# A change to a kernel

A Trainium2 kernel in raw Bass. Each change is traced through the code before it is run; then its result is given, and at the end why.

## The inputs

From the reference program:

~~~python
kernel_name = 'mk_rec_standalone_d1_rec_r8_0aeb01'
~~~

The reference program's inputs, by name, type and shape:

~~~text
r_group: int32 [512, 48]
L0_rec_person_embed: float32 [12501, 256]
L0_rec_first_embed: float32 [12500, 1]
L0_rec_p: float32 [256]
L0_rec_W1: float32 [256, 30]
L0_rec_b1: float32 [30]
L0_rec_W2: float32 [30, 1]
L0_rec_b2: float32 [1]
~~~

## The kernel

This version passes the check below. Lines that stand in the diff are not repeated here, as marked.

~~~python
import concourse.bass as bass
from concourse import mybir
from contextlib import ExitStack
def group_scores_program(nc, r_group, table, p, w1, b1, w2, b2, sum_rows, gate_rows, out):
    F32, I32 = mybir.dt.float32, mybir.dt.int32
    ALU, ACT, AX = mybir.AluOpType, mybir.ActivationFunctionType, mybir.AxisListType
    P = 128
    B, G = r_group.shape
    PERSONS, WIDTH = table.shape
    D = WIDTH - 2
    FIRSTS = PERSONS - 1
# ... lines 12 to 23 stand in the diff
    U = CH * QB
    SEGS = 3
    SEG = PAIRS // SEGS
    OB = 2 * QB
    GT = OB * G // P
    STEP_QUADS = 4
    STEP_B = STEP_QUADS * QB
    STEPS = B // STEP_B
    HALF_TILE = P // 2
    TILE_ROWS = B * G // P
    SOON = 2 * GT
# ... lines 35 to 48 stand in the diff
            return ctx.enter_context(nc.sbuf_tensor(name, shape, dt))
        def psum(name, shape):
            return ctx.enter_context(nc.psum_tensor(name, shape, F32))
        def sem(name):
            return ctx.enter_context(nc.semaphore(name))
        ident = sb("ident", [P, P])
# ... lines 55 to 61 stand in the diff
        raw_soon = sb("raw_soon", [P, SOON], I32)
        soon = sb("soon", [P, SOON])
        soon_neg = sb("soon_neg", [P, SOON])
        soon_idx = sb("soon_idx", [P, SOON], I32)
        raw_rows = sb("raw_rows", [IH, 2, P], I32)
        rows_in = sb("rows_in", [IH, 2, P])
        rows_neg = sb("rows_neg", [IH, 2, P])
        rows_of_persons = sb("rows_of_persons", [IH, 2, P])
        person_idx = sb("person_idx", [P, TILE_ROWS], I32)
        from_end = sb("from_end", [P, TILE_ROWS], I32)
        firsts_table = sb("firsts_table", [P, TILE_ROWS, 2])
        firsts = sb("firsts", [P, TILE_ROWS])
        group_of = sb("group_of", [P, GT, P])
        oct_of = sb("oct_of", [P, OCTS_BLOCK])
# ... lines 76 to 94 stand in the diff
        s_soon_idx, s_rows_ready, s_rowsT, s_idx = sem("s_soon_idx"), sem("s_rows_ready"), sem("s_rowsT"), sem("s_idx")
        s_gath_even = [sem("s_gath_even0"), sem("s_gath_even1")]
        s_gath_odd = [sem("s_gath_odd0"), sem("s_gath_odd1")]
        s_tabled = sem("s_tabled")
        s_firsts, s_by_oct = sem("s_firsts"), sem("s_by_oct")
        s_masks = sem("s_masks")
        s_members = sem("s_members")
        s_ringed = sem("s_ringed")
        s_first_seg = sem("s_first_seg")
        s_edve = sem("s_edve")
        s_eact = sem("s_eact")
# ... lines 106 to 125 stand in the diff
        def rows_of(slot, k0, nk):
            return pairs[:, slot, :, :, (k0 - 1) * RN:(k0 - 1 + nk) * RN].rearrange("p c b (k i) -> p (c b) k i", i=RN)
        def steps(eng, body):
            body(0)
            with eng.Fori(1, STEPS - 1) as n:
                body(n)
            body(STEPS - 1)
        def is_first(n):
            return isinstance(n, int) and n == 0
        def is_last(n):
            return isinstance(n, int) and n == STEPS - 1
        def quads_to(n, q):
            return STEP_QUADS * n + q + 1
        def rows_dve(n, q):
# ... lines 140 to 147 stand in the diff
            @block.sync
            def _(sp):
                flat = r_group.rearrange("b i -> (b i)")
                sp.dma_start(raw_soon[:, :], flat[0:SOON * P].rearrange("(j r) -> r j", r=P),
                             allow_slow_non_contiguous=True).then_inc(s_soon, 16)
                sp.dma_start(raw_rows[:, :, :], flat.rearrange("(h n r) -> n h r", h=2, r=P)).then_inc(s_rows, 16)
                sp.wait_ge(s_zero, 1)
                sp.dma_start(weights[:, :, 1:1 + HID], w1.rearrange("(c p) h -> p c h", p=P)).then_inc(s_const, 16)
                sp.dma_start(weights[:, :, 0:1], p.rearrange("(c p a) -> p c a", p=P, a=1),
# ... lines 157 to 198 stand in the diff
                sp.wait_ge(s_out, 16)
            @block.gpsimd
            def _(pool):
                def gather(o, tiles, done):
                    for j in tiles:
                        tile = GT * o + j
                        idx = (soon_idx if tile < SOON else person_idx)[:, tile:tile + 1]
                        nc.gpsimd.indirect_dma_start(
                            gathered[:, o % 2, j, :], None, table[:, :],
                            bass.IndirectOffsetOnAxis(ap=idx, axis=0)).then_inc(done[o % 2], 16)
                def gather_even(o):
                    gather(o, range(GT - 1), s_gath_even)
                def gather_odd(o):
                    gather(o, (GT - 1,), s_gath_odd)
                def multiply(n, q):
                    quad = STEP_QUADS * n + q
                    pool.wait_ge(s_ringed, quad + 1)
                    if quad >= 2:
# ... lines 217 to 227 stand in the diff
                                        base=0, pattern=[[-1, P]], channel_multiplier=1).then_inc(s_ident, 1)
                pool.wait_ge(s_soon_idx, 1)
# ... lines 230 to 241 stand in the diff
                nc.gpsimd.affine_select(out=oct_of[:, :], in_=oct_of[:, :], compare_op=ALU.is_ge, fill=0.0, base=0,
                                        pattern=[[-OB, OCTS_BLOCK]], channel_multiplier=1).then_inc(s_ident0, 1)
                pool.wait_ge(s_ident0, 3)
                nc.gpsimd.affine_select(out=groups8, in_=groups8, compare_op=ALU.is_ge, fill=0.0, base=G - 1,
# ... lines 246 to 259 stand in the diff
                def link(ins):
                    chain[0] += 1
                    ins.then_inc(s_chain, 1)
                    dve.wait_ge(s_chain, chain[0])
                def person_rows(idx, rows, neg, raw):
                    nc.vector.tensor_scalar(neg, raw, 0.0, None, ALU.is_lt)
                    link(nc.vector.tensor_scalar(rows, raw, float(PERSONS - 1), float(-PERSONS), ALU.min, ALU.max))
# ... lines 267 to 273 stand in the diff
                dve.wait_ge(s_rows, 16)
                link(nc.vector.tensor_copy(rows_in[:, :, :], raw_rows[:, :, :]))
                person_rows(rows_of_persons[:, :, :], rows_of_persons[:, :, :], rows_neg[:, :, :],
# ... lines 277 to 284 stand in the diff
                dve.wait_ge(s_const, 16 * (2 * QB + 4))
                link(nc.vector.tensor_reduce(out=w2_sum[:, :], in_=w2_all[:, :], axis=AX.X, op=ALU.add))
                link(nc.vector.tensor_scalar(w2_sum[:, :], w2_sum[:, :], 0.25, None, ALU.mult))
                nc.vector.scalar_tensor_tensor(out=bias2[:, :], in0=bias2[:, :], scalar=0.5, in1=w2_sum[:, :],
# ... lines 289 to 295 stand in the diff
                        dve.wait_ge(s_ringed, quads_to(n, q))
                        if not (is_first(n) and q < 2):
                            dve.wait_ge(s_score, quads_to(n, q - 2))
# ... lines 299 to 305 stand in the diff
                link(nc.vector.tensor_copy(firsts[:, :], firsts_table[:, :, 0]))
                nc.vector.copy_predicated(firsts[:, :], from_end[:, :], firsts_table[:, :, 1]).then_inc(s_firsts, 1)
                def pooled(g, num, sums, weight):
                    dve.wait_ge(s_exp, g + 1)
                    link(nc.vector.tensor_tensor_reduce(out=sums, in0=sums, in1=weight, scale=1.0, scalar=0.0,
                                                        op0=ALU.mult, op1=ALU.add, accum_out=num))
                for g in range(FG - 1):
                    pooled(g, stat[:, NUM, g:g + 1], all_sums[:, g, :], all_gates[:, g, :])
# ... lines 314 to 333 stand in the diff
                def transpose_quad(q, octs):
                    slot = q // 2
                    if q % 2 == 0:
                        pe.wait_ge(s_gath_even[slot], 16 * (GT - 1) * octs)
                        parts = ((0, 0, P, 0), (1, 0, HALF_TILE, P))
                    else:
                        pe.wait_ge(s_gath_odd[slot], 16 * octs)
                        parts = ((2, 0, P, HALF_TILE), (1, HALF_TILE, P, 0))
                    for c in range(CH):
                        for j, p0, p1, col in parts:
                            last = nc.tensor.transpose(members[:, q % 2, c * QB * G + col:c * QB * G + col + p1 - p0],
                                                       gathered[p0:p1, slot, j, c * P:(c + 1) * P], ident[p0:p1, p0:p1])
                    last.then_inc(s_members, 1)
                pe.wait_ge(s_rows_ready, 1)
                for k, rows in enumerate((rows_of_persons, rows_neg)):
                    for h in range(2):
                        last = nc.tensor.transpose(members[:, 1, (2 * k + h) * IH:(2 * k + h + 1) * IH], rows[:, h, :],
                                                   ident[0:IH, 0:IH])
                last.then_inc(s_rowsT, 1)
                transpose_quad(0, 1)
# ... lines 354 to 413 stand in the diff
                def ring_quad(n, q):
                    act.wait_ge(s_members, quads_to(n, q))
                    if q % 2:
                        slot, o = q // 2, 2 * n + q // 2
                        nc.scalar.copy(firsts_table[:, bass.ds(GT * o, GT), :], gathered[:, slot, :, D:D + 2]).then_inc(s_tabled, 1)
                    if not is_first(n):
                        act.wait_ge(s_edve, quads_to(n - 1, q))
# ... lines 421 to 431 stand in the diff
                                last = nc.scalar.activation(pairs[:, q % 2, c, t, col:col + G - 1 - a],
                                                            ringed[:, q, u, a + 1:G], ACT.Copy,
                                                            scale=ringed[:, q, u, a:a + 1])
                        col += G - 1 - a
                    last.then_inc(s_eact, 1)
                for q in range(2):
                    ring_quad(0, q)
# ... lines 439 to 450 stand in the diff
                    for q in range(STEP_QUADS):
# ... lines 452 to 490 stand in the diff
    import concourse.bacc as _bacc
    from concourse import mybir as _mybir
    from concourse.bass_utils import run_bass_kernel_spmd as _run
    nc = _bacc.Bacc("TRN2", target_bir_lowering=False, num_devices=1)
    person, first = _np.asarray(inputs['L0_rec_person_embed']), _np.asarray(inputs['L0_rec_first_embed'])
    laid_out = {'r_group': inputs['r_group'],
                'table': _np.concatenate([person, _np.concatenate([first, first[-1:]]),
                                          _np.concatenate([first[:1], first])], axis=1)}
    for name in _INS[3:]:
        laid_out[name] = inputs[name]
    arrays, args = {}, []
    for name, value in laid_out.items():
        a = _np.ascontiguousarray(value)
        arrays[f"in_{name}_dram"] = a
        args.append(nc.dram_tensor(f"in_{name}_dram", a.shape, _mybir.dt.from_np(a.dtype), kind="ExternalInput").ap())
    groups, members = inputs['r_group'].shape
    scratch = (groups, members * (members - 1) // 2)
    for name in ("sum_rows", "gate_rows"):
        args.append(nc.dram_tensor(name, scratch, _mybir.dt.float32, kind="Internal").ap())
    args.append(nc.dram_tensor("out_0_dram", (groups,), _mybir.dt.float32, kind="ExternalOutput").ap())
    group_scores_program(nc, *args)
    r = _run(nc, [arrays], core_ids=[0])
    return r.results[0]["out_0_dram"]
~~~

## The check

Each version is built for the chip and then run in the instruction-level simulator with its race detector on. The run must end, and the outputs must be finite and agree with the reference within bounds. A version can fail by a data race, a semaphore race, a deadlock, NaN or inf, wrong values, a read of memory that it has not written, or a refusal by the build. The simulator fills memory that was never written with NaN and refuses most reads of bytes that still belong to an earlier tile. The race detector takes semaphore waits and drains, with what follows from them, as order. Queue order serves between TensorE's matmuls and transposes, except in the row-tile case below; on another engine it does not order a compute instruction's write after an earlier compute instruction's read, whatever the distance. It also counts as data races, when nothing orders them, two engines on one PSUM bank and 32-partition quadrant, reads included; two matmuls from different row tiles of one tiling mode into one bank and quadrant; and two Pool instructions in which different Q7 cores both read or both write the same 16 partitions, the cores being counted from each operand's start partition. A wait on an engine's compute instruction covers its earlier compute instructions. Most reads of SBUF or PSUM bytes last written under another tensor's name are refused, padding included.

## Change 1, to the kernel above

~~~diff
--- before.py
+++ after.py
@@ -12,12 +12,15 @@
     HID = w1.shape[1]
     CH = D // P
     PAIRS = G * (G - 1) // 2
+    XH = 0
     HEADS = 2
-    RN = G - HEADS
-    ROWS = RN // 2 - 1
-    HALF = RN // 2
+    LEAD = XH + HEADS
+    RN = G - LEAD
+    ROWS = (RN - 1) // 2
+    HALF = RN // 2 if RN % 2 == 0 else 0
     HALF_AT = ROWS * RN
     HEADS_AT = HALF_AT + HALF
+    X_AT = HEADS_AT + sum(G - 1 - XH - a for a in range(HEADS))
     RING = G + ROWS
     QB = 4
     CT = P // QB
@@ -35,14 +38,21 @@
     SMALL = 2.0 ** -60
     ROWS_FIRST = -(-SEG // RN)
     ROWS_DVE = (16, 17, 16, 17)
-    ROWS_DVE_LAST = (16, 16, 16, 16)
+    ROWS_DVE_LAST = (15, 15, 15, 15)
     GATE_STRIDE = CT // QB
+    PQ = 2
+    GATE_ROWS = max(SEGS, STEP_QUADS)
+    QUARTER = SEG // QB
+    TAIL = SEGS * CT
+    EARLY_STEP = STEPS - 5
     FG = B // P
     LATE = P - STEP_B
+    LAST_ORDER = (0, 2, 1)
     OCTS_BLOCK = P // OB
     IH = TILE_ROWS // 2
     assert D == CH * P and PAIRS == SEGS * SEG and SEG <= 512 and GT * P == OB * G and 2 * QB * G == 3 * P and 1 + HID <= CT
-    assert STEPS * STEP_B == B and TILE_ROWS == STEPS * 2 * GT and HEADS_AT + 2 * G - 3 == PAIRS
+    assert STEPS * STEP_B == B and TILE_ROWS == STEPS * 2 * GT and X_AT + sum(G - 1 - a for a in range(XH)) == PAIRS
+    assert GATE_ROWS <= GATE_STRIDE and STEP_QUADS == 2 * PQ and 2 * SEG <= X_AT and SEG + QUARTER <= 512
     assert ROWS_FIRST < min(ROWS_DVE + ROWS_DVE_LAST) and max(ROWS_DVE + ROWS_DVE_LAST) < ROWS
     with ExitStack() as ctx:
         def sb(name, shape, dt=F32):
@@ -55,7 +65,8 @@
         spread = sb("spread", [P, P])
         weights = sb("weights", [P, CH, CT])
         bias1 = sb("bias1", [P, 1])
-        gate_w = sb("gate_w", [P, CT])
+        w2_col = sb("w2_col", [P, 1])
+        gate_w = sb("gate_w", [P, GATE_ROWS, CT])
         bias2 = sb("bias2", [P, 1])
         w2_all = sb("w2_all", [P, HID])
         w2_sum = sb("w2_sum", [P, 1])
@@ -76,19 +87,23 @@
         firsts_octs = sb("firsts_octs", [P, FG, OCTS_BLOCK])
         gathered = sb("gathered", [P, 2, GT, D + 2])
         ringed = sb("ringed", [P, STEP_QUADS, U, RING])
-        pairs = sb("pairs", [P, 2, CH, QB, PAIRS])
+        pairs = sb("pairs", [P, 2, CH, QB, X_AT])
         hidden = sb("hidden", [P, STEP_QUADS, PAIRS])
-        gates = sb("gates", [P, PAIRS])
+        gates = sb("gates", [P, 2, PQ, QUARTER])
         all_sums = sb("all_sums", [P, FG, PAIRS])
         all_gates = sb("all_gates", [P, FG, PAIRS])
-        last_sums = sb("last_sums", [P, PAIRS])
+        last_gates = sb("last_gates", [TAIL, SEG])
+        last_sums = sb("last_sums", [TAIL, SEG])
         stat = sb("stat", [P, 5, FG])
-        DEN, RDEN, NUM, FIRST, TOTAL = range(5)
-        last_stat = sb("last_stat", [P, 3])
-        total_last = sb("total_last", [P, FG])
+        DEN, NUM, RDEN, FIRST, TOTAL = range(5)
+        last_stat = sb("last_stat", [TAIL, 2])
+        last_rden = sb("last_rden", [P, 1])
         result = sb("result", [FG, P])
         members = psum("members", [P, 2, 512])
         score = psum("score", [P, 2, SEGS, 512])
+        gates_of = score[:, 0, 0:PQ, SEG:SEG + QUARTER]
+        last_gates_of = members[0:TAIL, 0, P:P + SEG]
+        last_ratio = members[:, 1, 3 * P:3 * P + 2]
         s_soon, s_rows, s_const, s_w2 = sem("s_soon"), sem("s_rows"), sem("s_const"), sem("s_w2")
         s_zero, s_ident0, s_ident = sem("s_zero"), sem("s_ident0"), sem("s_ident")
         s_scaled = sem("s_scaled")
@@ -106,20 +121,19 @@
         s_epool = sem("s_epool")
         s_score = sem("s_score")
         s_read = sem("s_read")
-        s_gates = sem("s_gates")
-        s_gates_read = sem("s_gates_read")
         s_sumout = [sem(f"s_sumout{q}") for q in range(STEP_QUADS)]
-        s_gateout = sem("s_gateout")
+        s_gateout = [sem(f"s_gateout{h}") for h in range(2)]
         s_last_score = sem("s_last_score")
         s_last_hidden = sem("s_last_hidden")
         s_last_made = sem("s_last_made")
+        s_last_tanh = sem("s_last_tanh")
+        s_stat, s_last_stat, s_ratio = sem("s_stat"), sem("s_last_stat"), sem("s_ratio")
         s_early, s_late = sem("s_early"), sem("s_late")
         s_last_sums = sem("s_last_sums")
-        s_exp, s_total, s_last_total, s_totalT, s_res, s_chain, s_out = (sem("s_exp"), sem("s_total"), sem("s_last_total"),
-                                                                         sem("s_totalT"), sem("s_res"), sem("s_chain"),
-                                                                         sem("s_out"))
+        s_exp, s_total, s_totalT, s_res, s_chain, s_out = (sem("s_exp"), sem("s_total"), sem("s_totalT"), sem("s_res"),
+                                                           sem("s_chain"), sem("s_out"))
         def ring_from(q, k0, nk):
-            a = ringed[:, q, 0:1, HEADS + k0:HEADS + 1 + k0]
+            a = ringed[:, q, 0:1, LEAD + k0:LEAD + 1 + k0]
             return bass.AP(a.tensor, a.offset, [a.ap[0], [RING, U], [1, nk], [1, RN]])
         def repeated(ring, nk):
             return bass.AP(ring.tensor, ring.offset, [ring.ap[0], ring.ap[1], [0, nk], [1, RN]])
@@ -140,8 +154,12 @@
             return (ROWS_DVE_LAST if is_last(n) else ROWS_DVE)[q]
         def is_last_quad(n, q):
             return is_last(n) and q == STEP_QUADS - 1
-        def gate_set(n):
-            return 0 if is_last(n) else 1
+        def half_before(n, q):
+            if q == 0 and not is_first(n):
+                return n - 1, 1
+            if q == PQ and not is_last(n):
+                return n, 0
+            return None
         def beyond(n, q):
             return is_last(n) and q >= STEP_QUADS
         with nc.Block() as block:
@@ -157,42 +175,52 @@
                              allow_slow_non_contiguous=True).then_inc(s_const, 16)
                 for t in range(QB):
                     sp.dma_start(bias1[CT * t + 1:CT * t + 1 + HID, :], b1.rearrange("(h a) -> h a", a=1)).then_inc(s_const, 16)
-                    sp.dma_start(gate_w[CT * t + 1:CT * t + 1 + HID, GATE_STRIDE * t:GATE_STRIDE * t + 1],
-                                 w2).then_inc(s_const, 16)
+                    sp.dma_start(w2_col[CT * t + 1:CT * t + 1 + HID, :], w2).then_inc(s_const, 16)
                 sp.dma_start(bias2[:, :], b2.rearrange("(a n) -> a n", a=1).broadcast_to([P, 1])).then_inc(s_const, 16)
                 sp.dma_start(w2_all[:, :], w2.rearrange("h a -> a h").broadcast_to([P, HID])).then_inc(s_const, 16)
                 def fetch_early(steps_done, done, pieces):
-                    sp.wait_ge(s_gateout, 16 * steps_done)
+                    for s in s_gateout:
+                        sp.wait_ge(s, 16 * PQ * SEGS * steps_done)
                     for s in s_sumout:
                         sp.wait_ge(s, 16 * steps_done)
                     for place, rows in pieces:
                         sp.dma_start(place, rows).then_inc(done, 16)
                 whole = P * (FG - 1)
+                def store_gates(n, h):
+                    for qq in range(PQ):
+                        quad_rows = gate_rows[bass.ds(STEP_B * n + QB * (PQ * h + qq), QB), :]
+                        for s in range(SEGS):
+                            part = quad_rows[:, s * SEG:(s + 1) * SEG].rearrange("t (j w) -> j t w", w=QUARTER)
+                            sp.dma_start(part, gates[s:P:GATE_STRIDE, h, qq, :]).then_inc(s_gateout[h], 16)
                 def step(n):
                     for q in range(STEP_QUADS):
                         if is_last(n) and q == 1:
                             fetch_early(STEPS - 1, s_late, [(dst[0:LATE, FG - 1, :], rows[whole:whole + LATE, :])
                                                             for dst, rows in ((all_gates, gate_rows), (all_sums, sum_rows))])
                         if is_last_quad(n, q):
-                            sp.wait_ge(s_last_hidden, SEGS)
-                        else:
-                            sp.wait_ge(s_read, quads_to(n, q))
+                            for i, s in enumerate(LAST_ORDER):
+                                sp.wait_ge(s_last_hidden, i + 1)
+                                sp.dma_start(last_sums[CT * s + q:CT * (s + 1):GATE_STRIDE, :],
+                                             hidden[0:P:CT, q, s * SEG:(s + 1) * SEG]).then_inc(s_last_sums, 16)
+                            continue
+                        sp.wait_ge(s_read, quads_to(n, q))
                         if is_last(n):
-                            sp.dma_start(last_sums[CT * q:CT * (q + 1):GATE_STRIDE, :],
-                                         hidden[0:P:CT, q, :]).then_inc(s_last_sums, 16)
+                            for s in range(SEGS):
+                                sp.dma_start(last_sums[CT * s + q:CT * (s + 1):GATE_STRIDE, :],
+                                             hidden[0:P:CT, q, s * SEG:(s + 1) * SEG]).then_inc(s_last_sums, 16)
                         else:
                             sp.dma_start(sum_rows[bass.ds(STEP_B * n + QB * q, QB), :],
                                          hidden[0:P:CT, q, :]).then_inc(s_sumout[q], 16)
-                    if not is_last(n):
-                        sp.wait_ge(s_gates_read, n + 1)
-                        sp.dma_start(gate_rows[bass.ds(STEP_B * n, STEP_B), :],
-                                     gates[0:P:GATE_STRIDE, :]).then_inc(s_gateout, 16)
-                with sp.Fori(0, STEPS - 2) as n:
+                        if half_before(n, q):
+                            store_gates(*half_before(n, q))
+                step(0)
+                with sp.Fori(1, EARLY_STEP) as n:
                     step(n)
                 fetch_early(STEPS - P // STEP_B, s_early,
                             [(dst[:, 0:FG - 1, :], rows[0:whole, :].rearrange("(g p) w -> p g w", p=P))
                              for dst, rows in ((all_gates, gate_rows), (all_sums, sum_rows))])
-                step(STEPS - 2)
+                with sp.Fori(EARLY_STEP, STEPS - 1) as n:
+                    step(n)
                 step(STEPS - 1)
                 sp.wait_ge(s_res, 1)
                 sp.dma_start(out.rearrange("(g p) -> g p", p=P), result[:, :]).then_inc(s_out, 16)
@@ -217,11 +245,11 @@
                         pool.wait_ge(s_score, quad - 1)
                     k0 = rows_dve(n, q) + 1
                     nc.gpsimd.tensor_tensor(rows_of(q % 2, k0, ROWS + 1 - k0),
-                                            repeated(ringed[:, q, :, HEADS:G], ROWS + 1 - k0),
+                                            repeated(ringed[:, q, :, LEAD:G], ROWS + 1 - k0),
                                             ring_from(q, k0, ROWS + 1 - k0), ALU.mult)
                     half = pairs[:, q % 2, :, :, HALF_AT:HEADS_AT].rearrange("p c b i -> p (c b) i")
-                    nc.gpsimd.tensor_tensor(half, ringed[:, q, :, HEADS:HEADS + HALF],
-                                            ringed[:, q, :, HEADS + HALF:G], ALU.mult).then_inc(s_epool, 1)
+                    nc.gpsimd.tensor_tensor(half, ringed[:, q, :, LEAD:LEAD + HALF],
+                                            ringed[:, q, :, LEAD + HALF:G], ALU.mult).then_inc(s_epool, 1)
                 nc.gpsimd.memset(ident[:, :], 0.0).then_inc(s_ident0, 1)
                 pool.wait_ge(s_ident0, 1)
                 nc.gpsimd.affine_select(out=ident[:, :], in_=ident[:, :], compare_op=ALU.not_equal, fill=1.0,
@@ -230,12 +258,18 @@
                 for o in range(2):
                     gather_even(o)
                     gather_odd(o)
-                nc.gpsimd.memset(spread[:, :], 0.0)
+                for n in range(STEPS):
+                    for q in range(STEP_QUADS):
+                        multiply(n, q)
+                        o = 2 * n + (q + 1) // 2 + 1
+                        if n == 0 and q == 1:
+                            pool.wait_ge(s_idx, 1)
+                        if 2 <= o < 2 * STEPS:
+                            (gather_even if q % 2 else gather_odd)(o)
                 nc.gpsimd.memset(group_of[:, :, :], 1.0)
-                nc.gpsimd.memset(oct_of[:, :], 1.0).then_inc(s_ident0, 1)
+                nc.gpsimd.memset(oct_of[:, :], 1.0)
+                nc.gpsimd.memset(spread[:, :], 0.0).then_inc(s_ident0, 1)
                 pool.wait_ge(s_ident0, 2)
-                nc.gpsimd.affine_select(out=spread[:, :], in_=spread[:, :], compare_op=ALU.not_equal, fill=1.0,
-                                        base=GATE_STRIDE * LATE, pattern=[[-GATE_STRIDE, P]], channel_multiplier=1)
                 groups8 = group_of[:, :, :].rearrange("p j (o g) -> p j o g", g=OB)
                 nc.gpsimd.affine_select(out=groups8, in_=groups8, compare_op=ALU.is_ge, fill=0.0, base=0,
                                         pattern=[[P, GT], [0, OCTS_BLOCK], [-G, OB]], channel_multiplier=1)
@@ -246,14 +280,12 @@
                                         pattern=[[-P, GT], [0, OCTS_BLOCK], [G, OB]], channel_multiplier=-1)
                 nc.gpsimd.affine_select(out=oct_of[:, :], in_=oct_of[:, :], compare_op=ALU.is_ge, fill=0.0, base=OB - 1,
                                         pattern=[[OB, OCTS_BLOCK]], channel_multiplier=-1).then_inc(s_masks, 1)
-                for n in range(STEPS):
-                    for q in range(STEP_QUADS):
-                        multiply(n, q)
-                        o = 2 * n + (q + 1) // 2 + 1
-                        if n == 0 and q == 1:
-                            pool.wait_ge(s_idx, 1)
-                        if 2 <= o < 2 * STEPS:
-                            (gather_even if q % 2 else gather_odd)(o)
+                last_of = spread[:, LATE:P].rearrange("p (q t) -> p q t", t=QB)
+                for s in range(SEGS):
+                    nc.gpsimd.affine_select(out=last_of, in_=last_of, compare_op=ALU.not_equal, fill=1.0, base=-CT * s,
+                                            pattern=[[-1, STEP_QUADS], [-GATE_STRIDE, QB]],
+                                            channel_multiplier=1).then_inc(s_ident0, 1)
+                    pool.wait_ge(s_ident0, 4 + s)
             @block.vector
             def _(dve):
                 chain = [0]
@@ -267,7 +299,8 @@
                     return nc.vector.scalar_tensor_tensor(out=idx, in0=neg, scalar=float(PERSONS), in1=rows,
                                                           op0=ALU.mult, op1=ALU.add)
                 nc.vector.memset(bias1[:, :], 0.0)
-                nc.vector.memset(gate_w[:, :], 0.0)
+                nc.vector.memset(gate_w[:, :, :], 0.0)
+                nc.vector.memset(w2_col[:, :], 0.0)
                 nc.vector.memset(weights[:, :, :], 0.0).then_inc(s_zero, 1)
                 dve.wait_ge(s_soon, 16)
                 person_rows(soon_idx[:, :], soon[:, :], soon_neg[:, :], raw_soon[:, :]).then_inc(s_soon_idx, 1)
@@ -277,8 +310,7 @@
                             rows_in[:, :, :]).then_inc(s_rows_ready, 1)
                 nc.vector.memset(last_sums[:, :], 0.0)
                 nc.vector.memset(stat[:, NUM, :], 0.0)
-                nc.vector.memset(stat[:, DEN, :], 1.0)
-                nc.vector.memset(total_last[:, :], 0.0)
+                nc.vector.memset(stat[:, DEN, :], 0.0)
                 dve.wait_ge(s_rowsT, 1)
                 nc.vector.tensor_copy(person_idx[:, :], members[:, 1, 0:TILE_ROWS])
                 nc.vector.tensor_copy(from_end[:, :], members[:, 1, TILE_ROWS:2 * TILE_ROWS]).then_inc(s_idx, 1)
@@ -289,7 +321,12 @@
                                                op0=ALU.mult, op1=ALU.add)
                 nc.vector.tensor_scalar(weights[:, :, 0:1], weights[:, :, 0:1], SMALL, None, ALU.mult)
                 nc.vector.tensor_scalar(weights[:, :, 1:1 + HID], weights[:, :, 1:1 + HID], 0.5, None, ALU.mult)
-                nc.vector.tensor_scalar(gate_w[:, :], gate_w[:, :], 0.25, None, ALU.mult)
+                for t in range(QB):
+                    own = gate_w[CT * t:CT * (t + 1), 0:1, GATE_STRIDE * t:GATE_STRIDE * t + 1]
+                    own = bass.AP(own.tensor, own.offset, [own.ap[0], [CT + 1, GATE_ROWS]])
+                    one = w2_col[CT * t:CT * (t + 1), :]
+                    one = bass.AP(one.tensor, one.offset, [one.ap[0], [0, GATE_ROWS]])
+                    nc.vector.tensor_scalar(own, one, 0.25, None, ALU.mult)
                 nc.vector.tensor_scalar(bias1[:, :], bias1[:, :], 0.5, None, ALU.mult).then_inc(s_scaled, 1)
                 def step(n):
                     for q in range(STEP_QUADS):
@@ -299,7 +336,7 @@
                         here = members[:, q % 2, 0:U * G].rearrange("p (u i) -> p u i", i=G)
                         for k0, nk, done in ((1, ROWS_FIRST, s_first_seg),
                                              (1 + ROWS_FIRST, rows_dve(n, q) - ROWS_FIRST, s_edve)):
-                            nc.vector.tensor_tensor(rows_of(q % 2, k0, nk), repeated(here[:, :, HEADS:G], nk),
+                            nc.vector.tensor_tensor(rows_of(q % 2, k0, nk), repeated(here[:, :, LEAD:G], nk),
                                                     ring_from(q, k0, nk), ALU.mult).then_inc(done, 1)
                 steps(dve, step)
                 dve.wait_ge(s_tabled, 2 * STEPS)
@@ -314,20 +351,25 @@
                 pooled(FG - 1, stat[0:LATE, NUM, FG - 1:FG], all_sums[0:LATE, FG - 1, :], all_gates[0:LATE, FG - 1, :])
                 dve.wait_ge(s_masks, 1)
                 dve.wait_ge(s_by_oct, 1)
-                octs = members[:, 0, 0:FG * OCTS_BLOCK].rearrange("p (g o) -> p g o", g=FG)
+                octs = members[:, 1, 0:FG * OCTS_BLOCK].rearrange("p (g o) -> p g o", g=FG)
                 mask = oct_of[:, :]
                 mask = bass.AP(mask.tensor, mask.offset, [mask.ap[0], [0, FG], mask.ap[1]])
-                link(nc.vector.tensor_tensor(firsts_octs[:, :, :], octs, mask, ALU.mult))
-                nc.vector.tensor_reduce(out=stat[:, FIRST, :], in_=firsts_octs[:, :, :], axis=AX.X, op=ALU.add)
-                link(nc.vector.reciprocal(stat[:, RDEN, :], stat[:, DEN, :]))
-                link(nc.vector.scalar_tensor_tensor(out=stat[:, TOTAL, :], in0=stat[:, NUM, :], scalar=1.0 / SMALL,
-                                                    in1=stat[:, RDEN, :], op0=ALU.mult, op1=ALU.mult))
-                nc.vector.tensor_tensor(stat[:, TOTAL, :], stat[:, TOTAL, :], stat[:, FIRST, :], ALU.add).then_inc(s_total, 1)
-                dve.wait_ge(s_last_sums, 16 * STEP_QUADS)
-                pooled(FG, last_stat[:, 0:1], last_sums[:, :], gates[:, :])
-                link(nc.vector.reciprocal(last_stat[:, 2:3], last_stat[:, 1:2]))
-                nc.vector.scalar_tensor_tensor(out=total_last[:, FG - 1:FG], in0=last_stat[:, 0:1], scalar=1.0 / SMALL,
-                                               in1=last_stat[:, 2:3], op0=ALU.mult, op1=ALU.mult).then_inc(s_last_total, 1)
+                nc.vector.tensor_tensor(firsts_octs[:, :, :], octs, mask, ALU.mult).then_inc(s_stat, 1)
+                dve.wait_ge(s_stat, 1)
+                link(nc.vector.tensor_reduce(out=stat[:, FIRST, :], in_=firsts_octs[:, :, :], axis=AX.X, op=ALU.add))
+                link(nc.vector.tensor_scalar(stat[:, FIRST, :], stat[:, FIRST, :], SMALL, None, ALU.mult))
+                link(nc.vector.reciprocal(stat[:, RDEN, 0:FG - 1], stat[:, DEN, 0:FG - 1]))
+                link(nc.vector.tensor_tensor(stat[:, TOTAL, 0:FG - 1], stat[:, NUM, 0:FG - 1], stat[:, RDEN, 0:FG - 1], ALU.mult))
+                link(nc.vector.tensor_tensor(stat[:, TOTAL, 0:FG - 1], stat[:, TOTAL, 0:FG - 1], stat[:, FIRST, 0:FG - 1], ALU.add))
+                dve.wait_ge(s_last_sums, 16 * SEGS * STEP_QUADS)
+                dve.wait_ge(s_exp, FG + 1)
+                nc.vector.tensor_tensor_reduce(out=last_sums[:, :], in0=last_sums[:, :], in1=last_gates[:, :], scale=1.0,
+                                               scalar=0.0, op0=ALU.mult, op1=ALU.add,
+                                               accum_out=last_stat[:, 1:2]).then_inc(s_last_stat, 1)
+                dve.wait_ge(s_ratio, 1)
+                link(nc.vector.reciprocal(last_rden[:, :], last_ratio[:, 0:1]))
+                nc.vector.scalar_tensor_tensor(out=stat[:, TOTAL, FG - 1:FG], in0=last_ratio[:, 1:2], scalar=last_rden[:, :],
+                                               in1=stat[:, FIRST, FG - 1:FG], op0=ALU.mult, op1=ALU.add).then_inc(s_total, 1)
             @block.tensor
             def _(pe):
                 pe.wait_ge(s_ident, 1)
@@ -354,60 +396,80 @@
                 pe.wait_ge(s_idx, 1)
                 transpose_quad(1, 1)
                 pe.wait_ge(s_scaled, 1)
-                def make_gates(n, s):
-                    for q in range(STEP_QUADS):
-                        last = nc.tensor.matmul(score[CT * q:CT * (q + 1), gate_set(n), s, 0:SEG], gate_w[:, :],
-                                                hidden[:, q, s * SEG:(s + 1) * SEG], start=True, stop=True)
-                    return last
+                def make_gates(h):
+                    for qq in range(PQ):
+                        for s in range(SEGS):
+                            for j in range(QB):
+                                at = s * SEG + j * QUARTER
+                                nc.tensor.matmul(gates_of[CT * j:CT * (j + 1), qq, :], gate_w[:, s, :],
+                                                 hidden[:, PQ * h + qq, at:at + QUARTER],
+                                                 start=(s == 0), stop=(s == SEGS - 1))
+                def make_last_gates(q, s):
+                    return nc.tensor.matmul(last_gates_of[CT * s:CT * (s + 1), :], gate_w[:, q, :],
+                                            hidden[:, q, s * SEG:(s + 1) * SEG], start=(q == 0), stop=(q == STEP_QUADS - 1))
                 def make_scores(q, s):
+                    width = min(SEG, X_AT - s * SEG)
                     for c in range(CH):
                         for t in range(QB):
-                            last = nc.tensor.matmul(score[CT * t:CT * (t + 1), q % 2, s, 0:SEG], weights[:, c, :],
-                                                    pairs[:, q % 2, c, t, s * SEG:(s + 1) * SEG],
+                            last = nc.tensor.matmul(score[CT * t:CT * (t + 1), q % 2, s, 0:width], weights[:, c, :],
+                                                    pairs[:, q % 2, c, t, s * SEG:s * SEG + width],
                                                     start=(c == 0), stop=(c == CH - 1))
                     return last
+                def make_head_scores(q):
+                    col = X_AT - (SEGS - 1) * SEG
+                    for a in range(XH):
+                        for c in range(CH):
+                            for t in range(QB):
+                                nc.tensor.matmul(score[CT * t:CT * (t + 1), q % 2, SEGS - 1, col:col + G - 1 - a],
+                                                 scaled_w[:, q % 2, c, t, a, :], ringed[:, q, c * QB + t, a + 1:G],
+                                                 start=(c == 0), stop=(c == CH - 1))
+                        col += G - 1 - a
                 def step(n):
                     for q in range(STEP_QUADS):
-                        if q == 1:
-                            if not is_first(n):
-                                pe.wait_ge(s_gates_read, n)
-                        elif not (is_first(n) and q == 0):
+                        if not (is_first(n) and q < 2):
                             pe.wait_ge(s_read, quads_to(n, q - 2))
                         pe.wait_ge(s_first_seg, quads_to(n, q))
-                        scored = [make_scores(q, 0)]
+                        first = make_scores(q, 0)
+                        make_head_scores(q)
+                        if is_last_quad(n, q):
+                            first.then_inc(s_last_score, 1)
+                            for earlier in range(q):
+                                pe.wait_ge(s_read, quads_to(n, earlier))
+                                for s in range(SEGS):
+                                    make_last_gates(earlier, s)
+                            pe.wait_ge(s_epool, quads_to(n, q))
+                            pe.wait_ge(s_eact, quads_to(n, q))
+                            make_scores(q, 2).then_inc(s_last_score, 1)
+                            pe.wait_ge(s_edve, quads_to(n, q))
+                            make_scores(q, 1).then_inc(s_last_score, 1)
+                            continue
+                        if half_before(n, q):
+                            pe.wait_ge(s_read, quads_to(n, q - 1))
+                            make_gates(half_before(n, q)[1])
                         pe.wait_ge(s_edve, quads_to(n, q))
                         if not beyond(n, q + 2):
                             transpose_quad((q + 2) % STEP_QUADS, n + 1 if q < 2 else n + 2)
                         pe.wait_ge(s_epool, quads_to(n, q))
-                        scored.append(make_scores(q, 1))
+                        make_scores(q, 1)
                         pe.wait_ge(s_eact, quads_to(n, q))
-                        scored.append(make_scores(q, 2))
-                        if is_last_quad(n, q):
-                            for ins in scored:
-                                ins.then_inc(s_last_score, 1)
-                        else:
-                            scored[-1].then_inc(s_score, 1)
-                        if q == 0 and not is_first(n):
-                            pe.wait_ge(s_read, quads_to(n, -1))
-                            for s in range(SEGS):
-                                last = make_gates(n - 1, s)
-                            last.then_inc(s_gates, 1)
+                        make_scores(q, 2).then_inc(s_score, 1)
                 steps(pe, step)
                 pe.wait_ge(s_firsts, 1)
                 pe.wait_ge(s_masks, 1)
                 for j in range(GT):
-                    last = nc.tensor.matmul(members[:, 0, 0:2 * STEPS], group_of[:, j, :], firsts[:, j:TILE_ROWS:GT],
+                    last = nc.tensor.matmul(members[:, 1, 0:2 * STEPS], group_of[:, j, :], firsts[:, j:TILE_ROWS:GT],
                                             start=(j == 0), stop=(j == GT - 1))
                 last.then_inc(s_by_oct, 1)
-                pe.wait_ge(s_read, STEPS * STEP_QUADS - 1)
-                for s in range(SEGS):
-                    pe.wait_ge(s_last_hidden, s + 1)
-                    make_gates(STEPS - 1, s).then_inc(s_last_made, 1)
-                pe.wait_ge(s_ident, 1)
+                for i, s in enumerate(LAST_ORDER):
+                    pe.wait_ge(s_last_hidden, i + 1)
+                    make_last_gates(STEP_QUADS - 1, s).then_inc(s_last_made, 1)
+                pe.wait_ge(s_stat, 1)
+                nc.tensor.matmul(last_ratio, ident[:, :], stat[:, DEN:NUM + 1, FG - 1], start=True, stop=False)
+                pe.wait_ge(s_last_stat, 1)
+                pe.wait_ge(s_ident0, 6)
+                nc.tensor.matmul(last_ratio, spread[0:TAIL, :], last_stat[:, :], start=False, stop=True).then_inc(s_ratio, 1)
                 pe.wait_ge(s_total, 1)
-                nc.tensor.matmul(members[0:FG, 1, 0:P], stat[:, TOTAL, :], ident[:, :], start=True, stop=False)
-                pe.wait_ge(s_last_total, 1)
-                nc.tensor.matmul(members[0:FG, 1, 0:P], total_last[:, :], spread[:, :], start=False,
+                nc.tensor.matmul(members[0:FG, 1, 0:P], stat[:, TOTAL, :], ident[:, :], start=True,
                                  stop=True).then_inc(s_totalT, 1)
             @block.scalar
             def _(act):
@@ -421,11 +483,11 @@
                         act.wait_ge(s_epool, quads_to(n - 1, q))
                     here = members[:, q % 2, 0:U * G].rearrange("p (u i) -> p u i", i=G)
                     nc.scalar.copy(ringed[:, q, :, 0:G], here)
-                    nc.scalar.copy(ringed[:, q, :, G:RING], here[:, :, HEADS:HEADS + ROWS]).then_inc(s_ringed, 1)
+                    nc.scalar.copy(ringed[:, q, :, G:RING], here[:, :, LEAD:LEAD + ROWS]).then_inc(s_ringed, 1)
                 def head_rows(n, q):
                     act.wait_ge(s_ringed, quads_to(n, q))
                     col = HEADS_AT
-                    for a in range(HEADS):
+                    for a in range(XH, LEAD):
                         for c in range(CH):
                             for t in range(QB):
                                 u = c * QB + t
@@ -439,12 +501,10 @@
                 for q in range(2):
                     head_rows(0, q)
                 act.wait_ge(s_scaled, 1)
-                def read_gates(n):
+                def read_gates(n, h):
                     if not is_first(n):
-                        act.wait_ge(s_gateout, 16 * n)
-                    act.wait_ge(s_gates, n + 1)
-                    nc.scalar.activation(gates[:, :].rearrange("p (s w) -> p s w", s=SEGS), score[:, gate_set(n), :, 0:SEG],
-                                         ACT.Tanh, bias=bias2[:, :]).then_inc(s_gates_read, 1)
+                        act.wait_ge(s_gateout[h], 16 * PQ * SEGS * n)
+                    return nc.scalar.activation(gates[:, h, :, :], gates_of, ACT.Tanh, bias=bias2[:, :])
                 def weigh(place, den):
                     nc.scalar.activation(place, place, ACT.Exp, scale=0.5, accum_out=den).then_inc(s_exp, 1)
                 def step(n):
@@ -452,39 +512,42 @@
                         after = (n, q + 2) if q < 2 else (n + 1, q - 2)
                         if not beyond(n, q + 2):
                             ring_quad(*after)
-                        if q == 0 and not is_first(n):
-                            read_gates(n - 1)
                         if is_last_quad(n, q):
                             continue
                         if not is_first(n):
                             act.wait_ge(s_sumout[q], 16 * n)
                         act.wait_ge(s_score, quads_to(n, q))
-                        nc.scalar.activation(hidden[:, q, :].rearrange("p (s w) -> p s w", s=SEGS),
-                                             score[:, q % 2, :, 0:SEG], ACT.Tanh, bias=bias1[:, :]).then_inc(s_read, 1)
+                        last = nc.scalar.activation(hidden[:, q, :].rearrange("p (s w) -> p s w", s=SEGS),
+                                                    score[:, q % 2, :, 0:SEG], ACT.Tanh, bias=bias1[:, :])
+                        if half_before(n, q):
+                            last = read_gates(*half_before(n, q))
+                        last.then_inc(s_read, 1)
                         if not beyond(n, q + 2):
                             head_rows(*after)
-                        if is_last(n) and q == 1:
-                            act.wait_ge(s_early, 32)
-                            weigh(all_gates[:, 0, :], stat[:, DEN, 0:1])
-                steps(act, step)
-                for g in range(1, FG - 1):
-                    weigh(all_gates[:, g, :], stat[:, DEN, g:g + 1])
+                step(0)
+                with act.Fori(1, STEPS - 3) as n:
+                    step(n)
+                for g in range(FG - 1):
+                    step(STEPS - 3 + g)
+                    if g == 0:
+                        act.wait_ge(s_early, 32)
+                    if g < FG - 2:
+                        weigh(all_gates[:, g, :], stat[:, DEN, g:g + 1])
+                act.wait_ge(s_sumout[STEP_QUADS - 1], 16 * (STEPS - 1))
+                for i, s in enumerate(LAST_ORDER):
+                    act.wait_ge(s_last_score, i + 1)
+                    nc.scalar.activation(hidden[:, STEP_QUADS - 1, s * SEG:(s + 1) * SEG], score[:, 1, s, 0:SEG], ACT.Tanh,
+                                         bias=bias1[:, :]).then_inc(s_last_hidden, 1)
+                    if i == 0:
+                        weigh(all_gates[:, FG - 2, :], stat[:, DEN, FG - 2:FG - 1])
+                act.wait_ge(s_last_made, SEGS)
+                nc.scalar.activation(last_gates[:, :], last_gates_of, ACT.Tanh, bias=bias2[0:TAIL, :]).then_inc(s_last_tanh, 1)
                 act.wait_ge(s_late, 32)
                 weigh(all_gates[0:LATE, FG - 1, :], stat[0:LATE, DEN, FG - 1:FG])
-                act.wait_ge(s_sumout[STEP_QUADS - 1], 16 * (STEPS - 1))
-                for s in range(SEGS):
-                    act.wait_ge(s_last_score, s + 1)
-                    nc.scalar.activation(hidden[:, STEP_QUADS - 1, s * SEG:(s + 1) * SEG], score[:, 1, s, 0:SEG], ACT.Tanh,
-                                         bias=bias1[:, :]).then_inc(s_last_hidden, 1)
-                act.wait_ge(s_gateout, 16 * (STEPS - 1))
-                for s in range(SEGS):
-                    act.wait_ge(s_last_made, s + 1)
-                    nc.scalar.activation(gates[:, s * SEG:(s + 1) * SEG], score[:, gate_set(STEPS - 1), s, 0:SEG],
-                                         ACT.Tanh, bias=bias2[:, :]).then_inc(s_gates_read, 1)
-                act.wait_ge(s_gates_read, STEPS - 1 + SEGS)
-                weigh(gates[:, :], last_stat[:, 1:2])
+                act.wait_ge(s_last_tanh, 1)
+                weigh(last_gates[:, :], last_stat[:, 0:1])
                 act.wait_ge(s_totalT, 1)
-                nc.scalar.activation(result[:, :], members[0:FG, 1, 0:P], ACT.Tanh, scale=0.5).then_inc(s_res, 1)
+                nc.scalar.activation(result[:, :], members[0:FG, 1, 0:P], ACT.Tanh, scale=0.5 / SMALL).then_inc(s_res, 1)
 _INS = ['r_group', 'L0_rec_person_embed', 'L0_rec_first_embed', 'L0_rec_p', 'L0_rec_W1', 'L0_rec_b1', 'L0_rec_W2', 'L0_rec_b2']
 def kernel(**inputs):
     import numpy as _np
~~~

### Trace

1. Inventory.
 - Constants: XH=0, LEAD=2, X_AT, PQ, GATE_ROWS, QUARTER, TAIL, EARLY_STEP, LAST_ORDER; ROWS_DVE_LAST 16→15.
 - Buffers: `w2_col`; `gate_w` [P,4,32]; `gates` [P,2,2,QUARTER]; `last_gates` and `last_sums` [96,SEG]; `last_stat`; `last_rden`. PSUM views are `gates_of` (score slot 0, banks 0-1), `last_gates_of` (members bank 0), `last_ratio` (members bank 1).
 - Semaphores: `s_gates`, `s_gates_read`, `s_last_total` go; `s_gateout[2]`, `s_last_tanh`, `s_stat`, `s_last_stat`, `s_ratio` come.
 - SP: six gate stores per half step, segmented last sums, loops split at 27.
 - Pool: masks move behind the multiplies; `spread` is rebuilt.
 - DVE: new `gate_w` fill and tail. PE: gates by halves, last gates accumulated in members, merged ratio. ACT: gate reads after each even tanh, rearranged tail.

2. Numbers. 2·4·G = 384 gives G=48, PAIRS=1128, SEG=376, QUARTER=94. RN=46, ROWS=45//2=22, HALF=23, HALF_AT=1012, HEADS_AT=1035, X_AT=1035+47+46=1128. GT=3. ACT runs `STEPS - 3 + g` for `range(FG - 1)`, which is complete if FG=4: B=512, STEPS=32, LATE=112, EARLY_STEP=27. `2 * SEG <= X_AT` is 752≤1128 and SEG+QUARTER=470. The name `scaled_w` has no definition, but `for a in range(XH)` has no trip, so it is never evaluated.

3. Gate weights. `own` steps CT+1=33 over 4 elements from column 8t, so row r holds its weight in column 8t+r; the furthest offset is 24+99=123 of 128. `w2_col` is zeroed before the `s_zero` increment, and SP waits for that before the DMA. DMAs on `s_const`: 2+8+2=12=2·QB+4. Both SBUF operands start in quadrant t. The `gate_w` memset lies behind many `link` waits, and `s_scaled` covers the fill.

4. `make_gates`: for (qq,s,j) the output is quadrant j, bank (0,qq), columns 376:470, rows 8t+s, started at s=0 and ended at s=2. Does the start damage the score group of that bank? The Trainium skill's PSUM page says `first_mm` clears the bits of bank × quadrant and leaves the data. `make_scores(q, 0)` has issued both its c values before, and segment 1 starts only after the gates; PSUM writes of matmuls land in issue order. No group is open across another.

5. Gate inputs and reads. At q=0 PE waits `s_read` ≥ 4n, so quads 2,3 of n-1 are ready; at q=2 it waits 4n+2, quads 0,1. ACT reads `gates_of` after `s_score(n,q)` with q even, and only the gate read increments `s_read`. The next slot-0 writer, quad q+2, waits for that count. In between PE writes slot 1, which is other banks. Closed by `pe.wait_ge(s_read, quads_to(n, q - 2))`.

6. Can the added PE wait at q=2 cycle? `s_read(n,1)` needs ACT's `ring_quad(n,3)`, whose transpose PE issued at q=1, and `s_score(n,1)`, issued at q=1 too. ACT's next need, members of (n+1,0), comes after that read. There is no cycle. At n=0, q=0 no half exists; at n=1, q=0 the half is (0,1) and ACT waits for gateout[1] ≥ 0; at n=31, q=0 it is (30,1), and q=2 gives None.

7. `gates` reuse. ACT waits `s_gateout[h]` ≥ 96n before it overwrites half h. Six DMAs share the semaphore, so partial counts say nothing, but only full batches are awaited, and batch n+1 is issued only after ACT saw batch n full. So SP's early wait at 96·24 cannot be filled by later batches. The late fetch waits 96·31; batches 0..30 are issued for both halves, (30,1) at q=0 just before. SP's loops run 0, 1-26, 27-30, 31: each once.

8. Store layout. Partition s+8m has m=4j+t; the destination `"t (j w) -> j t w"` walks j, t, w. 16·94 = 4·4·94 elements, same order. The shapes [4,4,94] and [16,94] differ. Is that refused? The blocking is on the DRAM side, and the SBUF side keeps partitions in dim 0 as the skill's DMA page demands. The Trainium skill does not say whether the builder wants equal shapes; this stays an uncertainty, not a finding.

9. Hidden reuse. `hidden[:,3]` of n-1 is read by gates at PE (n,0), before `s_score(n,3)`, or `s_last_score` in the last step. `hidden[:,0]` is read at (n-1,2). Both precede the increments for which ACT waits.

10. Last quad. ROWS_DVE_LAST=15 puts DVE's end at 690. Segment 2 starts at 752, so it needs Pool (rows 16-22, half) and ACT heads: `s_epool` and `s_eact` are waited. Segment 1 (376-752) follows `s_edve` as well. The increments go in order 0,2,1, equal to LAST_ORDER on ACT, SP and PE.

11. `last_gates_of`, bank 0, columns 128:504. Quad 2's transpose sits there; PE waited `s_edve(31,2)` at q=2, and DVE had waited `s_ringed`, so both readers are done. `beyond` stops a further transpose. Groups start at q=0 in quadrants 0-2 and stay open until q=3. Does `by_oct` clear them? It now targets `members[:, 1, ...]`, another bank. DVE's concurrent members reads are in bank 1 too.

12. Bank 1 at the end: `by_oct`; DVE reads `octs` and increments `s_stat`; PE waits it before `last_ratio`; DVE waits `s_ratio` to read; `s_total` precedes the final matmul. The two ratio matmuls both start at partition 0, and nothing starts bank 1 between them. `s_stat` also covers DEN and NUM, since `pooled(3)` waited `s_exp` 4. Rows 112-127 of both are memset to 0.

13. `spread`: 1 where p=32s+8t+q, column 112+4q+t; `last_sums` rows are 32s+q+8t. They match. Counts: memset 2, unchanged select 3, then 4,5,6; PE waits 6. `last_stat` column 0 comes from ACT's fifth exp, for which DVE waits before `s_last_stat`. Unused rows have zero sums and finite gates.

14. Arithmetic. FIRST is scaled by SMALL, totals stay times SMALL, and the final scale is 0.5/SMALL: the same value. RDEN column 3 is never written and never read. TOTAL has columns 0:3, then 3. The last STT has one PSUM tensor input. `s_last_sums` totals 9+3=12 DMAs, matching 16·3·4.

15. Tail order. ACT exps: 0 after step 29, 1 after step 30, 2 in the tail, late block 4th, last gates 5th; DVE waits in that order. PE's `s_firsts` is incremented before DVE's pooling, and Pool's masks need nothing of the tail. `s_last_made` follows ACT's three last tanhs. Nothing cycles. SBUF shrinks: `gates` and `last_sums` lose more than `last_gates` and `gate_w` add.

16. Weighing. No fault on any schedule was found. The riskiest access is the accumulation left open in members bank 0, closed by `by_oct` moving to `members[:, 1, ...]` and by the `s_edve` wait at q=2. What remains is the builder's view of the reshaped store. The forecast is a pass.

Verdict before the run: it passes the check (chance of passing: 83 in 100).

### Result

The version passed the check. It also gave the right result on a Trainium2 chip.

## Why change 1 passed

A near version failed with a data race:

~~~text
PsumBankConflict: PSUM bank conflict (core 0): PE WRITE(score) and the earlier Activation READ(score) both use PSUM bank 2, partitions 0-31, and nothing orders them: the earlier instruction is Activation instruction #80 and engine PE is only synchronized with Activation instructions through #79.
Prior Instruction I-2308 : ACT Activation out=[dt.float32@gates_set:[[376, 128], [1, 188]]] in=[dt.float32@score_set+376:[[3072, 128], [512, 2], [1, 94]], dt.float32@bias2_set:[[1, 128], [1, 1]], 1, 0] func=ActivationFunctionType.Tanh  update:S[s_gates_read]++1
[cut]
~~~

From that version to this one (the hunks that bear on the fault; 5 others are left out):

~~~diff
--- before.py
+++ after.py
@@ -102,5 +102,5 @@
         members = psum("members", [P, 2, 512])
         score = psum("score", [P, 2, SEGS, 512])
-        gates_of = [score[:, h, 0:PQ, SEG:SEG + QUARTER] for h in range(2)]
+        gates_of = score[:, 0, 0:PQ, SEG:SEG + QUARTER]
         last_gates_of = members[0:TAIL, 0, P:P + SEG]
         last_ratio = members[:, 1, 3 * P:3 * P + 2]
@@ -443,10 +444,7 @@
                             make_scores(q, 1).then_inc(s_last_score, 1)
                             continue
-                        if (q == 0 and not is_first(n)) or (q > 0 and not is_last(n)):
-                            before, bq = (n - 1, STEP_QUADS - 1) if q == 0 else (n, q - 1)
-                            pe.wait_ge(s_read, quads_to(before, bq))
-                            if bq % PQ == 0 and not is_first(before):
-                                pe.wait_ge(s_gates_read, two_quads(before, bq // PQ) - 2)
-                            make_gates(before, bq)
+                        if half_before(n, q):
+                            pe.wait_ge(s_read, quads_to(n, q - 1))
+                            make_gates(half_before(n, q)[1])
                         pe.wait_ge(s_edve, quads_to(n, q))
                         if not beyond(n, q + 2):
@@ -507,5 +505,5 @@
                     if not is_first(n):
                         act.wait_ge(s_gateout[h], 16 * PQ * SEGS * n)
-                    nc.scalar.activation(gates[:, h, :, :], gates_of[h], ACT.Tanh, bias=bias2[:, :]).then_inc(s_gates_read, 1)
+                    return nc.scalar.activation(gates[:, h, :, :], gates_of, ACT.Tanh, bias=bias2[:, :])
                 def weigh(place, den):
                     nc.scalar.activation(place, place, ACT.Exp, scale=0.5, accum_out=den).then_inc(s_exp, 1)
@@ -520,10 +518,9 @@
                             act.wait_ge(s_sumout[q], 16 * n)
                         act.wait_ge(s_score, quads_to(n, q))
-                        nc.scalar.activation(hidden[:, q, :].rearrange("p (s w) -> p s w", s=SEGS),
-                                             score[:, q % 2, :, 0:SEG], ACT.Tanh, bias=bias1[:, :]).then_inc(s_read, 1)
-                        if q == 0 and not is_first(n):
-                            read_gates(n - 1, 1)
-                        if q == 2 and not is_last(n):
-                            read_gates(n, 0)
+                        last = nc.scalar.activation(hidden[:, q, :].rearrange("p (s w) -> p s w", s=SEGS),
+                                                    score[:, q % 2, :, 0:SEG], ACT.Tanh, bias=bias1[:, :])
+                        if half_before(n, q):
+                            last = read_gates(*half_before(n, q))
+                        last.then_inc(s_read, 1)
                         if not beyond(n, q + 2):
                             head_rows(*after)
~~~

The easiest place to break is `gates_of`, which borrows columns of score slot 0. ACT must finish reading it before PE scores quad q+2 into the same banks. PE guards that write only with `pe.wait_ge(s_read, quads_to(n, q - 2))`. It is enough because on even quads `last = read_gates(*half_before(n, q))` precedes `last.then_inc(s_read, 1)`: the count rises at the gate read, and by the stated check a wait on a compute instruction covers its engine's earlier compute instructions, so the hidden tanh too.

The near version put `s_read` on the hidden tanh and `s_gates_read` on the gate read after it. PE's `s_gates_read` wait stood before `make_gates`, after `make_scores(q, 0)`. The message fits: Activation #80 reads `score_set+376` over two banks and updates `s_gates_read`, while PE is synchronized only through #79, likely the hidden tanh. The PE write is likely the next slot-0 score; the message does not name its instruction.

The rule comes from the message and the PSUM skill page: two engines on one bank and 32-partition quadrant need order, though the columns differ. This version passed in the simulator and gave the right result on a chip.

The trace in hindsight. The forecast was right. Step 5 decided it: "only the gate read increments `s_read`", with the slot-0 writer waiting for that count. Step 1's "gate reads after each even tanh" is false: n=0, q=0 and n=31, q=2 have none, so 62 of 64 even quads carry one; step 6 already gives None for both. Step 16 names members bank 0 as the riskiest access, but the near run failed on the score banks that step 5 had closed. The result settles step 8's doubt: the store between [4,4,94] and [16,94] builds and runs. The other counts recompute as written. Step 2 inferred FG=4 from the loop over `STEPS - 3 + g`.

To carry over. When a second result is placed in spare columns of a PSUM bank, check that the wait guarding the bank's next matmul write covers the last read of that bank, not only an earlier read on the same engine.
